# A change to a kernel

A Trainium2 kernel in raw Bass. Each change is traced through the code before it is run; then its result is given, and at the end why.

## The inputs

From the reference program:

~~~python
kernel_name = 'mk_xattn_seq_d2_seqx_r4_954af4'
~~~

The reference program's inputs, by name, type and shape:

~~~text
x: float32 [16, 256, 512]
ctx_2048: float32 [16, 256, 512]
mask_1x1xSxS2_fc1: float32 [1, 1, 256, 256]
mask_Bx1xSxS2_ff1: float32 [16, 1, 256, 256]
L0_xattn_ln1_s: float32 [512]
L0_xattn_ln1_b: float32 [512]
L0_xattn_w_qkv: float32 [512, 1536]
L0_xattn_b_qkv: float32 [1536]
L0_xattn_w_ao: float32 [512, 512]
L0_xattn_b_ao: float32 [512]
L0_xattn_ln2_s: float32 [512]
L0_xattn_ln2_b: float32 [512]
L0_xattn_w_q: float32 [512, 512]
L0_xattn_b_q: float32 [512]
L0_xattn_w_kv: float32 [512, 1024]
L0_xattn_b_kv: float32 [1024]
L0_xattn_w_co: float32 [512, 512]
L0_xattn_b_co: float32 [512]
L0_xattn_ln3_s: float32 [512]
L0_xattn_ln3_b: float32 [512]
L0_xattn_w1: float32 [512, 2048]
L0_xattn_b1: float32 [2048]
L0_xattn_w2: float32 [2048, 512]
L0_xattn_b2: float32 [512]
L1_xattn_ln1_w: float32 [512]
L1_xattn_ln1_b: float32 [512]
L1_xattn_ln2_w: float32 [512]
L1_xattn_ln2_b: float32 [512]
L1_xattn_maa_x: float32 [512]
L1_xattn_maa_w: float32 [512]
L1_xattn_maa_k: float32 [512]
L1_xattn_maa_v: float32 [512]
L1_xattn_maa_r: float32 [512]
L1_xattn_maa_g: float32 [512]
L1_xattn_maa_w1: float32 [512, 160]
L1_xattn_maa_w2: float32 [5, 32, 512]
L1_xattn_time_decay: float32 [512]
L1_xattn_decay_w1: float32 [512, 64]
L1_xattn_decay_w2: float32 [64, 512]
L1_xattn_faaaa: float32 [32, 16, 1]
L1_xattn_Wr: float32 [512, 512]
L1_xattn_Wk: float32 [512, 512]
L1_xattn_Wv: float32 [512, 512]
L1_xattn_Wg: float32 [512, 512]
L1_xattn_Wo: float32 [512, 512]
L1_xattn_gn_w: float32 [512]
L1_xattn_gn_b: float32 [512]
L1_xattn_fmaa_k: float32 [512]
L1_xattn_fmaa_r: float32 [512]
L1_xattn_fWk: float32 [512, 512]
L1_xattn_fWr: float32 [512, 512]
L1_xattn_fWv: float32 [512, 512]
~~~

## The kernel

This version passes the check below. Parts that the changes do not touch are left out, as marked.

~~~python
from contextlib import ExitStack
import numpy as np
from concourse import mybir
F32 = mybir.dt.float32
F32R = mybir.dt.float32r
ALU = mybir.AluOpType
ACT = mybir.ActivationFunctionType
AX = mybir.AxisListType.X
P = 128
B, T, C = 16, 256, 512
KC = C // P
TC = T // P
NH, HD = 16, 32
HPC = P // HD
FF = 4 * C
FC = FF // P
RH, RS = 32, 16
DM, NMIX = 32, 5
DD = 64
# ... lines 20 to 32 left out
class Units:
    def __init__(self, uses):
        self.uses = uses
        self.at = {name: i for i, (name, _, _) in enumerate(uses)}
        self.per = {}
        self.order = {}
        for name, _, reader in uses:
            self.per[reader] = self.per.get(reader, 0) + 1
            self.order[name] = self.per[reader]
    def filled(self, it, name):
        return it * len(self.uses) + (self.at[name] + 1)
# ... lines 44 to 61 left out
def layernorm_stats(nc, x, stats, mv, ve):
    for tc in range(TC):
        nc.vector.bn_stats(stats[:, tc, :], x[:, tc, :])
    nc.vector.drain()
    for tc in range(TC):
        nc.vector.bn_aggr(mv[:, tc, :], stats[:, tc, :])
    nc.vector.drain()
    return nc.vector.tensor_scalar(ve[:, :], mv[:, :, 1], EPS, None, ALU.add)
def layernorm_apply(nc, x, mv, rstd, xhat):
    for tc in range(TC):
# ... lines 72 to 77 stand in the diff
    B_Q, B_K, B_V = ("b_q", "b_qx"), ("b_k", "b_kx"), ("b_v", "b_vx")
    SELF, CROSS = 0, 1
    LT = 3
    FILLS = {0: ["q3"], 1: ["k2"], 2: ["k3"], 3: ["ctx2"], 4: ["ctx3", "v0"], 5: ["v1"], 6: ["out0", "encT0"], 7: ["lnT0", "lnT1"], 8: ["encT1"], 9: ["out1", "q0"], 10: ["k0"], 11: ["ctx0", "q1"], 12: ["k1"], 13: ["q2"], 14: ["ctx1"]}
    AT = {"xb": 1, "root": 4, "stats": 4, "apply": 6}
    SPLIT_AT = {"q": (2, 3, 7, 8), "k": (2, 3, 4, 5), "v": (10, 11, 12, 13), "o": (12, 13, 14, 15)}
    PART = {"attn": ("k2", "q3", "k3", "v0", "v1", "ctx0", "ctx1"), "lag": ("ctx2", "ctx3", "out0", "out1"),
            "front": ("encT0", "encT1", "lnT0", "lnT1", "q0", "k0", "q1", "k1", "q2")}
    PART_OF = {name: part for part, names in PART.items() for name in names}
    SHIFT = {"attn": 0, "lag": -1, "front": 1}
    units = Units([(name, i % 4, "act" if name in ("lnT0", "lnT1", "v0", "v1") else "dve")
                   for i, name in enumerate(name for n in range(NH) for name in FILLS.get(n, []))])
    with ExitStack() as ctx:
        def sb(name, *shape, dtype=F32):
            return ctx.enter_context(nc.sbuf_tensor(tag + name, list(shape), dtype))
        def split(name, *shape):
            return sb(name + "_high", *shape, dtype=F32R), sb(name + "_low", *shape, dtype=F32R)
        def sem(name):
            return ctx.enter_context(nc.semaphore(tag + name))
        x_in = w["x_in"]
        xb = sb("xb", P, TC, C)
        lnT = sb("lnT", P, KC, T)
        ln_parts = split("ln", P, KC, T)
        enc = sb("enc", P, TC, C)
        src_parts = (ln_parts, split("enc", P, KC, T))
        parts_qk = sb("parts_qk", P, 2, 4, 2, T, dtype=F32R)
        HIGH, LOW = {"q": 1, "k": 2}, {"q": 0, "k": 3}
        SLOTS = (slice(1, 3), slice(1, 4, 2), slice(0, 3, 2))
# ... lines 106 to 112 stand in the diff
        t = sb("t", P, 2, TC, T)
        prob = sb("prob", P, 4, TC, T)
        probT = sb("probT", P, 2 * HPC, TC, T)
        raw = sb("raw", P, 3, 2, C)
        stage = {"q": prob[:, :, :, :].rearrange("p c s t -> p c (s t)"),
                 "k": probT[:, 0:KC, :, :].rearrange("p c s t -> p c (s t)"),
                 "v": probT[:, KC:2 * KC, :, :].rearrange("p c s t -> p c (s t)"),
                 "o": raw[:, 0:2, :, :].rearrange("p a c n -> p (a c) n")}
        HALVES = [(name, i) for name in "kqvo" for i in range(2)]
# ... lines 122 to 124 left out
        stats = sb("stats", P, TC, 6)
# ... lines 126 to 131 left out
        ps_t = ctx.enter_context(nc.psum_tensor(tag + "ps_t", [P, 2, TC, T], F32))
        row_loaded, x_loaded, xb_loaded = sem("row_loaded"), sem("x_loaded"), sem("xb_loaded")
        enc_loaded, mask_loaded, out_stored = sem("enc_loaded"), sem("mask_loaded"), sem("out_stored")
        mask_released = sem("mask_released")
        filled = sem("filled")
        emptied = {"act": sem("emptied_act"), "dve": sem("emptied_dve")}
        stats_ready, rstd_ready, xhat_ready = sem("stats_ready"), sem("rstd_ready"), sem("xhat_ready")
        xb_ready, out_ready = sem("xb_ready"), sem("out_ready")
        weight_loaded, half_loaded = {n: sem("loaded_" + n) for n in weights}, [sem(f"half_loaded_{i}") for i in range(3)]
        weight_high, weight_split = sem("weight_high"), {n: sem("split_" + n) for n in weights}
        high_ready, ln_split, qk_split = sem("high_ready"), sem("ln_split"), sem("qk_split")
        stacked = [sem(f"stacked_{g}") for g in range(HPC)]
# ... lines 144 to 149 stand in the diff
        weights_d = {"q": ((d["w_qkv"], 0), (d["w_q"], 0)), "k": ((d["w_qkv"], 1), (d["w_kv"], 0)),
                     "v": ((d["w_qkv"], 2), (d["w_kv"], 1)), "o": ((d["w_ao"], 0), (d["w_co"], 0))}
        def head(k, h):
            return k * NH + (h + 1)
        def behind(k, n, lag):
# ... lines 155 to 160 stand in the diff
        QK = [name for name in SPLIT if name[0] in "qk"]
        LATE = len([name for name in QK if PART_OF[name] == "attn"])
        def high_done(k, name):
            return (k + 1) * len(SPLIT) + (SPLIT.index(name) + 1)
        def iterations(engine, body):
            body(-1, {"front": SELF})
            body(0, {"attn": SELF, "front": SELF})
            with engine.Fori(1, B - 1) as k:
                body(k, {"attn": SELF, "lag": SELF, "front": SELF})
            body(B - 1, {"attn": SELF, "lag": SELF, "front": CROSS})
            body(B, {"attn": CROSS, "lag": SELF, "front": CROSS})
            with engine.Fori(B + 1, 2 * B - 1) as k:
                body(k, {"attn": CROSS, "lag": CROSS, "front": CROSS})
            body(2 * B - 1, {"attn": CROSS, "lag": CROSS})
            body(2 * B, {"lag": CROSS})
        def quarter(name, c, phase):
            high, low = [x[:, c, :] for x in weights[name]]
# ... lines 178 to 183 stand in the diff
            return [(name, SPLIT_AT[name].index(n)) for name in names
                    if isinstance(k, int) and k == meet[name] and n in SPLIT_AT[name]]
        with nc.Block() as block:
            @block.sync
            def _(sp):
                def matrix(name, phase):
                    src, third = weights_d[name][phase]
                    return src.rearrange("(c p) n -> p c n", p=P)[:, :, third * C:(third + 1) * C]
                def load_weight(name):
                    sp.dma_start(stage[name], matrix(name, SELF)).then_inc(weight_loaded[name], 16)
                sp.sem_inc(out_stored, 16)
                sp.dma_start(x_in[:, :, :], x_d[0]).then_inc(x_loaded, 16)
                load_weight("q")
                sp.dma_start(w["ident"][:, :], d["ident"]).then_inc(dsem["ident"], 16)
                sp.dma_start(w["cols"][:, :], d["cols"]).then_inc(dsem["cols"], 16)
# ... lines 199 to 205 left out
                def stack_up(split, pair):
                    sp.wait_ge(qk_split, split)
# ... lines 208 to 216 left out
                def second_pair(k):
                    stack_up((k + 1) * 2 * KC, 1)
                def load_x(k, phase, buffer, loaded):
                    if phase == SELF:
                        src = x_d[k]
                    else:
                        sp.wait_ge(out_stored, 16 * (k - B) + 32)
                        src = x2_d[k - B]
                    sp.dma_start(buffer[:, :, :], src).then_inc(loaded, 16)
                def load_front(k, phase):
                    sp.wait_ge(filled, units.filled(k - 1, "lnT1"))
                    load_x(k, phase, x_in, x_loaded)
                    if phase == CROSS:
                        sp.wait_ge(filled, units.filled(k - 1, "encT1"))
                        sp.dma_start(enc[:, :, :], enc_d[k - B]).then_inc(enc_loaded, 16)
# ... lines 232 to 238 left out
                def store(k, phase):
                    sp.wait_ge(out_ready, k + 1)
                    dst = x2_d[k] if phase == SELF else x3_d[k - B]
                    sp.dma_start(dst, xb[:, :, :]).then_inc(out_stored, 16)
                def load_half(name, i):
                    at = HALVES.index((name, i))
                    if at < 3:
                        sp.wait_ge(weight_split["o"], KC)
                    else:
                        before, half = HALVES[at - 3]
                        sp.wait_ge(weight_split[before], KC + 2 * half + 2)
                    sp.dma_start(raw[:, at % 3, :, :], matrix(name, CROSS)[:, 2 * i:2 * i + 2, :]
                                 ).then_inc(half_loaded[at % 3], 16)
# ... lines 252 to 277 left out
                second_pair(B)
# ... lines 279 to 282 left out
                with sp.Fori(B + 1, 2 * B - 1) as k:
                    load_front(k + 1, CROSS)
                    second_pair(k)
                    load_mask(k + 1)
# ... lines 287 to 295 stand in the diff
                sp.wait_ge(out_stored, (2 * B + 1) * 16)
            @block.gpsimd
            def _(pool):
                nc.gpsimd.memset(w["neghalf"][:, :], -0.5)
                nc.gpsimd.drain()
                def split_quarter(name, c, phase):
                    high, low, whole = quarter(name, c, phase)
                    if phase == SELF:
                        pool.wait_ge(weight_loaded[name], 16)
                    else:
                        pool.wait_ge(filled, units.filled(*LAST_USE[name]))
                        at = HALVES.index((name, c // 2))
                        pool.wait_ge(half_loaded[at % 3], 16 * (at // 3) + 16)
                    nc.gpsimd.tensor_copy(high, whole)
                    nc.gpsimd.drain()
                    nc.gpsimd.tensor_tensor(low, whole, high, ALU.subtract).then_inc(weight_split[name], 1)
                def body(k, parts):
                    for n in range(NH):
                        if n == AT["xb"] and "lag" in parts:
                            pool.wait_ge(xb_loaded, 16 * k)
                            nc.gpsimd.tensor_tensor(xb[:, :, :], xb[:, :, :],
                                                    row_out[:, parts["lag"], :].unsqueeze(1).to_broadcast([P, TC, C]),
                                                    ALU.add).then_inc(xb_ready, 1)
                        kk, h = behind(k, n, 1)
                        if ("lag" if n < 1 else "attn") in parts:
                            pool.wait_ge(rsum_ready, head(kk, h))
# ... lines 322 to 328 stand in the diff
                        for name, c in quarters_at(k, n, ("q", "v", "o")):
                            split_quarter(name, c, CROSS)
                    if isinstance(k, int) and k == -1:
# ... lines 332 to 337 left out
            def _(act):
                act.wait_ge(dsem["cols"], 16)
                act.sem_inc(emptied["act"], units.per["act"])
                def high_quarter(name, c, phase):
                    high, low, whole = quarter(name, c, phase)
                    if phase == SELF:
                        act.wait_ge(weight_loaded[name], 16)
                    else:
                        act.wait_ge(filled, units.filled(*LAST_USE[name]))
                        at = HALVES.index((name, c // 2))
                        act.wait_ge(half_loaded[at % 3], 16 * (at // 3) + 16)
                    nc.scalar.copy(high, whole).then_inc(weight_high, 1)
                for c in range(KC):
                    high_quarter("q", c, SELF)
                def move(k, name, phase):
# ... lines 353 to 355 left out
                    if name[:-1] == "encT":
                        act.wait_ge(filled, units.filled(k + 1, name))
                        nc.scalar.copy(src_parts[phase][0][:, 2 * i:2 * i + 2, :], two).then_inc(high_ready, 1)
                    elif name[:-1] == "lnT":
                        act.wait_ge(filled, units.filled(k + 1, name))
# ... lines 361 to 367 left out
                    elif name[0] == "v":
                        act.wait_ge(filled, units.filled(k + 1, name))
                        nc.scalar.copy(v[:, i, :], u).then_inc(emptied["act"], 1)
                    elif name[0] in "qk":
                        act.wait_ge(filled, units.filled(k + 1, name))
# ... lines 373 to 375 left out
                    else:
                        act.wait_ge(filled, units.filled(k + 1, name))
                        nc.scalar.activation(ctx_parts[0][:, i, :], u[:, 0:T], ACT.Identity,
                                             bias=col(w["cols"], B_V[phase], i)).then_inc(high_ready, 1)
                def body(k, parts):
                    for n in range(NH):
# ... lines 382 to 389 left out
                        if ("lag" if n < LT else "attn") in parts:
                            act.wait_ge(pt_filled, head(kk, h))
                            g = h // HPC
                            if not first(kk) or g >= 2:
                                act.wait_ge(filled, units.filled(kk + 1, f"ctx{(g + 2) % 4}"))
                            nc.scalar.copy(probT[:, h % (2 * HPC), :, :], ps_t[:, h % 2, :, :]).then_inc(pt_copied, 1)
                        for name in FILLS.get(n, []):
# ... lines 397 to 400 left out
                            else:
                                nc.scalar.drain()
# ... lines 403 to 408 stand in the diff
                dve.sem_inc(emptied["dve"], units.per["dve"])
                def low_quarter(name, c, phase):
                    high, low, whole = quarter(name, c, phase)
                    dve.wait_ge(weight_high, KC * phase + c + 1)
                    nc.vector.tensor_tensor(low, whole, high, ALU.subtract).then_inc(weight_split[name], 1)
# ... lines 414 to 420 left out
                def move(k, name, parts):
# ... lines 422 to 430 left out
                    if name[:-1] == "lnT":
                        dve.wait_ge(emptied["act"], units.emptied(k + 1, name))
                        high, low = [x[:, 2 * i:2 * i + 2, :] for x in ln_parts]
                        nc.vector.tensor_tensor(low, lnT[:, 2 * i:2 * i + 2, :], high, ALU.subtract).then_inc(ln_split, 1)
                    elif name[:-1] == "encT":
                        dve.wait_ge(high_ready, high_done(k, name))
                        high, low = [x[:, 2 * i:2 * i + 2, :] for x in src_parts[phase]]
                        nc.vector.tensor_tensor(low, u.rearrange("p (a n) -> p a n", a=2), high,
                                                ALU.subtract).then_inc(emptied["dve"], 1)
                    elif name[:-1] == "out":
                        if i == 0:
                            dve.wait_ge(xb_ready, k)
                        dve.wait_ge(filled, units.filled(k + 1, name))
                        nc.vector.tensor_tensor(xb[:, i, :], u, xb[:, i, :], ALU.add).then_inc(emptied["dve"], 1)
# ... lines 445 to 447 left out
                    else:
# ... lines 449 to 451 left out
                        else:
                            high, low = [parts_qk[:, i // 2, x[name[0]], i % 2, :] for x in (HIGH, LOW)]
                            bias = B_Q if name[0] == "q" else B_K
                        nc.vector.scalar_tensor_tensor(low, u[:, 0:T], col(w["cols"], bias[phase], i), high, ALU.add,
                                                       ALU.subtract).then_inc(emptied["dve"], 1)
# ... lines 457 to 459 left out
                def body(k, parts):
# ... lines 461 to 464 left out
                    for n in range(NH):
                        if "attn" in parts:
                            dve.wait_ge(s_filled, head(k, n))
                            if not first(k) or n >= 2:
# ... lines 469 to 477 left out
                        kk, h = behind(k, n, 1)
# ... lines 479 to 488 stand in the diff
                                for c in range(KC):
# ... lines 490 to 495 stand in the diff
                        move(k, name, parts)
                iterations(dve, body)
            @block.tensor
            def _(pe):
                pe.wait_ge(dsem["ident"], 16)
# ... lines 501 to 507 left out
                def fill(k, name, phase):
# ... lines 509 to 511 left out
                    if what in ("encT", "lnT"):
                        if what == "lnT":
                            pe.wait_ge(xhat_ready, k + 2)
                        else:
                            pe.wait_ge(enc_loaded, 16 * (k - B) + 32)
                        src = x_in if what == "lnT" else enc
# ... lines 518 to 522 left out
                    elif what in ("q", "k"):
                        if name == "q0":
                            pe.wait_ge(weight_split["q"], KC * (phase + 1))
                            pe.wait_ge(ln_split, 2 * k + 4)
                        if name == "k0":
                            pe.wait_ge(weight_split["k"], KC * (phase + 1))
                            if phase == CROSS:
                                pe.wait_ge(emptied["dve"], units.emptied(k + 1, "encT1"))
                        op = product(u[:, 0:T], [x[:, :, i * P:(i + 1) * P] for x in weights[what]],
                                     ln_parts if what == "q" else src_parts[phase])
                    elif what == "v":
                        if i == 0:
                            pe.wait_ge(weight_split["v"], KC * (phase + 1))
                        op = product(u, [x[:, :, i * P:(i + 1) * P] for x in src_parts[phase]], weights["v"])
                    elif what == "out":
                        if i == 0:
                            pe.wait_ge(weight_split["o"], KC * (phase + 1))
# ... lines 540 to 552 left out
                    op.then_inc(filled, 1)
                def body(k, parts):
                    for n in range(NH):
# ... lines 556 to 575 left out
                        for name in FILLS.get(n, []):
# ... lines 577 to 580 left out
                            else:
                                nc.tensor.drain()
                                pe.wait_ge(emptied[reader], value)
                                pe.sem_inc(filled, 1)
                iterations(pe, body)
def phase_b(nc, d, w, dsem):
    with ExitStack() as ctx:
        def sb(name, *shape, dtype=F32):
            return ctx.enter_context(nc.sbuf_tensor("b_" + name, list(shape), dtype))
        def split(name, *shape):
            return sb(name + "_high", *shape, dtype=F32R), sb(name + "_low", *shape, dtype=F32R)
        def sem(name):
            return ctx.enter_context(nc.semaphore("b_" + name))
        NU = FC // 2
        units = Units([(f"up{i}", i % 6, "act") for i in range(NU)] +
                      [("down0", 6, "dve"), ("lnT0", 2, "act"), ("lnT1", 3, "act"), ("down1", 7, "dve")])
        x_in = w["x_in"]
        xb = sb("xb", P, TC, C)
        x4 = sb("x4", P, TC, C)
        shared = sb("shared", P, 6, C * TC)
        lnT = shared[:, 0, :].rearrange("p (c n) -> p c n", c=KC)
        h, hh = [shared[:, i:i + 2, :].rearrange("p s (u a n) -> p (s u) a n", u=2, a=2) for i in (1, 3)]
# ... lines 603 to 609 stand in the diff
        rstd = sb("rstd", P, TC)
        row_b2 = sb("row_b2", P, C)
        ps = ctx.enter_context(nc.psum_tensor("b_ps", [P, 8, 512], F32))
        row_loaded, x_loaded, x4_stored = sem("row_loaded"), sem("x_loaded"), sem("x4_stored")
        weights_loaded = [sem(f"weights_loaded_{i}") for i in range(4)]
        weight_high, weight_split, ln_split = sem("weight_high"), sem("weight_split"), sem("ln_split")
        filled = sem("filled")
        emptied = {"act": sem("emptied_act"), "dve": sem("emptied_dve")}
        stats_ready, rstd_ready, xhat_ready = sem("stats_ready"), sem("rstd_ready"), sem("xhat_ready")
        xb_ready, x4_ready = sem("xb_ready"), sem("x4_ready")
        inner_ready, tanh_ready, gelu_ready = sem("inner_ready"), sem("tanh_ready"), sem("gelu_ready")
        gelu_high, gelu_split = sem("gelu_high"), sem("gelu_split")
# ... lines 622 to 649 stand in the diff
                    sp.dma_start(x_in[:, :, :], x_d[it + 1]).then_inc(x_loaded, 16)
                    sp.wait_ge(x4_ready, it + 1)
                    sp.dma_start(x4_d[it], x4[:, :, :]).then_inc(x4_stored, 16)
                sp.dma_start(xb[:, :, :], x_d[B - 1]).then_inc(x_loaded, 16)
                sp.wait_ge(filled, units.filled(B - 1, "lnT1"))
                sp.dma_start(x_in[:, :, :], x4_d[0]).then_inc(dsem["x_next"], 16)
                sp.wait_ge(x4_ready, B)
                sp.dma_start(x4_d[B - 1], x4[:, :, :]).then_inc(x4_stored, 16)
                sp.wait_ge(x4_stored, (B + 1) * 16)
            @block.gpsimd
            def _(pool):
# ... lines 661 to 686 stand in the diff
                def take_lnT(it):
                    for a in range(2):
                        name = f"lnT{a}"
                        act.wait_ge(filled, units.filled(it + 1, name))
# ... lines 691 to 695 left out
                        nc.scalar.copy(ln_parts[0][:, 2 * a:2 * a + 2, :],
                                       lnT[:, 2 * a:2 * a + 2, :]).then_inc(emptied["act"], 1)
                def item(it, last):
# ... lines 699 to 704 stand in the diff
                            for c in range(2):
                                bias = col(w["cols"], "b1", 2 * i + c)
# ... lines 707 to 712 stand in the diff
                            nc.scalar.activation(s, s, ACT.Tanh, scale=GELU_A).then_inc(tanh_ready, 1)
                        if i >= 2:
                            j = i - 2
                            act.wait_ge(gelu_ready, it * NU + (j + 1))
                            nc.scalar.copy(act_parts[0][:, 2 * j:2 * j + 2, :],
# ... lines 718 to 744 stand in the diff
                        dve.wait_ge(emptied["act"], units.emptied(it + 1, f"lnT{a}"))
                        high, low = [x[:, 2 * a:2 * a + 2, :] for x in ln_parts]
                        nc.vector.tensor_tensor(low, lnT[:, 2 * a:2 * a + 2, :], high, ALU.subtract).then_inc(ln_split, 1)
                def gelu(it):
                    for i in range(NU + 2):
                        if i < NU:
                            dve.wait_ge(emptied["act"], units.emptied(it + 1, f"up{i}"))
                            s = hh[:, i % 4, :, :]
# ... lines 753 to 758 stand in the diff
                            dve.wait_ge(tanh_ready, it * NU + i)
                            nc.vector.scalar_tensor_tensor(act2[:, j % 2, :, :], hh[:, j % 4, :, :], 1.0,
                                                           h[:, j % 4, :, :], ALU.add, ALU.mult).then_inc(gelu_ready, 1)
                        if i >= 2:
                            j = i - 2
                            dve.wait_ge(gelu_high, it * NU + (j + 1))
                            high, low = [x[:, 2 * j:2 * j + 2, :] for x in act_parts]
                            nc.vector.tensor_tensor(low, act2[:, j % 2, :, :], high, ALU.subtract).then_inc(gelu_split, 1)
                def item(it, last):
                    gelu(it)
                    normalise(it + 1)
                    for tc in range(TC):
                        name = f"down{tc}"
                        if tc == 0:
                            dve.wait_ge(xb_ready, it + 1)
                            dve.wait_ge(x4_stored, 16 * it + 16)
                        dve.wait_ge(filled, units.filled(it + 1, name))
                        nc.vector.scalar_tensor_tensor(x4[:, tc, :], ps[:, units.unit(name), :], 0.5, xb[:, tc, :],
                                                       ALU.mult, ALU.add).then_inc(emptied["dve"], 1)
                        if tc == 0 and not last:
# ... lines 779 to 789 stand in the diff
            def _(pe):
                def unit(it, name):
# ... lines 792 to 794 left out
                def triple(out, stationary, moving, start, stop):
                    (sh, sl), (mh, ml) = stationary, moving
                    nc.tensor.matmul(out, sh, mh, start=start, stop=False)
                    nc.tensor.matmul(out, sh, ml, start=False, stop=False)
                    return nc.tensor.matmul(out, sl, mh, start=False, stop=stop)
# ... lines 800 to 807 stand in the diff
                                                         x_in[:, tc, (2 * a + c) * P:(2 * a + c + 1) * P],
                                                         w["ident"][:, :])
                        op.then_inc(filled, 1)
# ... lines 811 to 824 stand in the diff
                                nc.tensor.drain()
                                pe.sem_inc(filled, 2)
                            else:
# ... lines 828 to 833 stand in the diff
                                        [x[:, m, :] for x in w2_parts], m == 0, m == FC - 1)
                        op.then_inc(filled, 1)
                pe.sem_inc(filled, NU + 1)
# ... lines 837 to 844 stand in the diff
    MIX = ("w", "k", "r", "v", "g")
# ... lines 846 to 848 left out
    AT = {"y": 1, "variance": 2, "root": 2, "norm": 2, "gate": 3, "ln2_root": 6, "ln2_norm": 8, "sxc": 8, "scale_k": 9, "scale_r": 11, "add_k": 9, "add_r": 9, "out": 15, "ln1_stats": 11, "ln1_root": 10, "ln1_norm": 12, "sx": 12, "scale_x": 14, "add_x": 13, "rk": 6}
# ... lines 850 to 864 left out
    units, units_0 = table(FILLS), table(FILLS_0)
# ... lines 866 to 876 left out
    with ExitStack() as ctx:
        def sb(name, *shape, dtype=F32):
            return ctx.enter_context(nc.sbuf_tensor("c_" + name, list(shape), dtype))
        def sem(name):
            return ctx.enter_context(nc.semaphore("c_" + name))
# ... lines 882 to 885 left out
        x_in = w["x_in"]
# ... lines 887 to 920 left out
        acc = ctx.enter_context(nc.psum_tensor("c_acc", [P, KC, T], F32))
        vb = ctx.enter_context(nc.psum_tensor("c_vb", [P, KC, T], F32))
        ps = ctx.enter_context(nc.psum_tensor("c_ps", [P, 4, 2 * T], F32))
        weights_loaded = {n: sem(n + "_loaded") for n in WEIGHTS_C}
# ... lines 925 to 929 left out
        x_loaded, x5_loaded, s0_loaded, out_stored = sem("x_loaded"), sem("x5_loaded"), sem("s0_loaded"), sem("out_stored")
        filled = sem("filled")
        emptied = {"act": sem("emptied_act"), "dve": sem("emptied_dve")}
        stats_ready = {n: sem(n + "_stats_ready") for n in norm}
        rstd_ready = {n: sem(n + "_rstd_ready") for n in norm}
        xhat_ready = {n: sem(n + "_xhat_ready") for n in norm}
# ... lines 936 to 957 left out
        def half(k, n, i):
            return k * 2 * RS + (2 * n + i + 1)
        def first(k):
            return isinstance(k, int) and k == 0
# ... lines 962 to 980 left out
        with nc.Block() as block:
            @block.sync
            def _(sp):
# ... lines 984 to 992 left out
                def load_weight(n):
                    dst = mix2[DD:2 * DD, 2, :] if n == "decay_w2" else w[n][0:P]
                    if n == "Wv":
                        dst = g2T[:, :, :, :].rearrange("p a (c b) n -> p (a c) (b n)", b=2)
# ... lines 997 to 1049 left out
            def _(pool):
# ... lines 1051 to 1058 left out
                def inverse_deviation(name, count):
                    _, mv, ve, rstd, shift = norm[name]
                    pool.wait_ge(stats_ready[name], count)
                    nc.gpsimd.tensor_tensor(rstd[:, :], ve[:, :], neghalf[:, :], ALU.pow)
                    nc.gpsimd.drain()
                    nc.gpsimd.tensor_tensor(shift[:, :], shift[:, :], rstd[:, :], ALU.mult).then_inc(rstd_ready[name], 1)
# ... lines 1065 to 1135 left out
            def _(act):
# ... lines 1137 to 1155 left out
                def late_weights():
                    act.wait_ge(weights_loaded["Wv"], 16)
                    staged = g2T[:, :, :, :].rearrange("p a (c b) n -> p (a c) (b n)", b=2)
                    for m in range(KC):
                        for i in range(4):
                            at = m * P + 32 * ((i + 2 * (m // 2)) % 4)
# ... lines 1162 to 1168 left out
                def normalise(name, src, dst):
                    _, _, _, rstd, shift = norm[name]
                    for tc in range(TC):
                        op = nc.scalar.activation(dst[:, tc, :], src[:, tc, :], ACT.Identity, bias=shift[:, tc:tc + 1],
                                                  scale=rstd[:, tc:tc + 1])
                    op.then_inc(xhat_ready[name], 1)
# ... lines 1175 to 1300 left out
            def _(dve):
# ... lines 1302 to 1309 left out
                def constants():
                    dve.wait_ge(consts_loaded, 16)
                    nc.vector.scalar_tensor_tensor(centre[:, :], same_in[:, :], -1.0 / RS, w["ident"][:, :], ALU.mult, ALU.add)
                    low, high = [w["ident"][:, i * 64:(i + 1) * 64].unsqueeze(2).to_broadcast([P, 64, RS]) for i in range(2)]
# ... lines 1314 to 1316 left out
                def begin_norm(name, src, tc):
                    stats, mv, ve, _, shift = norm[name]
# ... lines 1319 to 1473 left out
            def _(pe):
# ... lines 1475 to 1492 left out
                def weights(name):
# ... lines 1494 to 1519 left out
                def fill(k, name, other):
                    what, i = (name[:-1], int(name[-1])) if name not in ("t", "Xt") else ("t", 0)
                    u = channels(k, name)
                    if what in ("g", "k", "r", "v"):
                        m = MIX.index(what)
                        at = (MIX_0 if before(k, 0) else MIX).index(what)
# ... lines 1526 to 1598 left out
                def take(k, names, parts, par):
                    for name in names:
# ... lines 1601 to 1608 left out
                        else:
                            nc.tensor.drain()
                            pe.sem_inc(filled, 1)
                def broadcast_v(k, n, i, par):
# ... lines 1613 to 1615 left out
                    if not first(k) or n > 0:
                        pe.wait_ge(scanned, half(k, n - 1, i))
# ... lines 1618 to 1655 left out
WEIGHTS_C = {"maa_w1": (KC, NMIX * DM), "decay_w1": (KC, DD), "decay_w2": (C,), "Wk": (KC, C),
             "Wr": (KC, C), "Wv": (KC, C), "Wg": (KC, C), "Wo": (KC, C), "fWk": (KC, C),
             "fWr": (KC, C), "fWv": (KC, C)}
def build_program(nc, d, out):
    with ExitStack() as ctx:
        def sb(name, *shape):
            return ctx.enter_context(nc.sbuf_tensor("w_" + name, list(shape), F32))
        w = {"ident": sb("ident", P, P), "cols": sb("cols", P, NCOL), "neghalf": sb("neghalf", P, TC)}
        w["x_in"] = sb("x_in", P, TC, C)
        dsem = {n: ctx.enter_context(nc.semaphore("loaded_" + n)) for n in ("ident", "cols", "x_next")}
# ... lines 1666 to 1673 stand in the diff
    from concourse.bass_utils import run_bass_kernel_spmd
    g = {k: np.asarray(v) for k, v in inputs.items()}
    L0 = {k[9:]: v for k, v in g.items() if k.startswith("L0_xattn_")}
    L1 = {k[9:]: v for k, v in g.items() if k.startswith("L1_xattn_")}
    vectors = {
        "ln1_s": L0["ln1_s"], "ln1_b": L0["ln1_b"], "b_q": L0["b_qkv"][:C], "b_k": L0["b_qkv"][C:2 * C], "b_v": L0["b_qkv"][2 * C:],
        "ln2_s": L0["ln2_s"], "ln2_b": L0["ln2_b"], "b_qx": L0["b_q"], "b_kx": L0["b_kv"][:C], "b_vx": L0["b_kv"][C:],
# ... lines 1681 to 1683 left out
        "time_decay": L1["time_decay"], "faaaa": L1["faaaa"].reshape(C), "gn_w": L1["gn_w"], "gn_b": L1["gn_b"], "fmaa_k": L1["fmaa_k"],
# ... lines 1685 to 1721 left out
~~~

## The check

Each version is built for the chip and then run in the instruction-level simulator with its race detector on. The run must end, and the outputs must be finite and agree with the reference within bounds. A version can fail by a data race, a semaphore race, a deadlock, NaN or inf, wrong values, a read of memory that it has not written, or a refusal by the build. The simulator fills memory that was never written with NaN and refuses most reads of bytes that still belong to an earlier tile.

## Change 1, to the kernel above

~~~diff
--- before.py
+++ after.py
@@ -72,6 +72,8 @@
         last = nc.vector.tensor_scalar(xhat[:, tc, :], x[:, tc, :], mv[:, tc, 0:1], rstd[:, tc:tc + 1],
                                        ALU.subtract, ALU.mult)
     return last
+def flat_parts(x):
+    return x[:, :, :].rearrange("p c n -> p (c n)")
 def attentions(nc, d, w, dsem):
     tag = "a_"
     LN_S, LN_B = ("ln1_s", "ln2_s"), ("ln1_b", "ln2_b")
@@ -106,7 +108,9 @@
         stack = sb("stack", 3 * HD, 2, HPC, KC, T, dtype=F32R)
         v = sb("v", P, TC, C)
         ctx_parts = split("ctx", P, KC, T)
-        weights = {n: split("w_" + n, P, KC, C) for n in ("q", "k", "v", "o")}
+        weights = {n: [flat_parts(x)[:, i * KC * C:(i + 1) * KC * C].rearrange("p (c n) -> p c n", c=KC) for i in range(2)]
+                   for n, x in zip("qk", w["w1_first"])}
+        weights.update({n: split("w_" + n, P, KC, C) for n in ("v", "o")})
         mask_in = sb("mask_in", P, TC, T)
         mask = sb("mask", P, TC, T)
         mneg = sb("mneg", P, TC, T)
@@ -144,6 +148,7 @@
         s_filled, t_ready = sem("s_filled"), sem("t_ready")
         exp_done, rsum_ready, prob_ready = sem("exp_done"), sem("rsum_ready"), sem("prob_ready")
         pt_filled, pt_copied = sem("pt_filled"), sem("pt_copied")
+        w1_loaded, w1_high = [sem(f"w1_loaded_{c}") for c in range(KC)], sem("w1_high")
         x_d, x2_d, x3_d, enc_d = [d[n].rearrange("b (c p) n -> b p c n", p=P) for n in ("x", "x2", "x3", "ctx_2048")]
         mask_d = d["mask_cross"].rearrange("b o (c p) n -> b p (o c) n", p=P)
         self_d = d["mask_self"].rearrange("a o (c p) n -> p (a o c) n", p=P)
@@ -155,6 +160,8 @@
             return (k, n - lag) if n >= lag else (k - 1, n - lag + NH)
         def first(k):
             return isinstance(k, int) and k == 0
+        def normed(k, parts):
+            return "front" in parts or isinstance(k, int) and k == 2 * B - 1
         def present(name, parts):
             return PART_OF[name] in parts and not (name[:-1] == "encT" and parts["front"] == SELF)
         SPLIT = [name for n in range(NH) for name in FILLS.get(n, []) if name[:-1] in ("q", "k", "ctx", "encT")]
@@ -178,6 +185,13 @@
             if phase == SELF:
                 return high, low, stage[name][:, c, :]
             return high, low, raw[:, HALVES.index((name, c // 2)) % 3, c % 2, :]
+        W1_AT = (4, 5, 6, 7, 8, 9, 10, 11)
+        def w1_stage(c):
+            return raw[:, c, :, :] if c < 3 else enc[:, :, :]
+        def w1_eighths(k, n):
+            for i in [W1_AT.index(n)] if isinstance(k, int) and k == 2 * B - 1 and n in W1_AT else []:
+                high, low = [x[:, i // 2, i % 2 * C:i % 2 * C + C] for x in w["w1_first"]]
+                yield i, high, low, w1_stage(i // 2)[:, i % 2, :]
         LAST_USE = {"q": (B, "q3"), "k": (B, "k3"), "v": (B, "v1"), "o": (B + 1, "out1")}
         def quarters_at(k, n, names):
             meet = {"q": B - 1, "k": B - 1, "v": B - 1, "o": B}
@@ -287,9 +301,14 @@
                     store(k - 1, CROSS)
                     load_xb(k, CROSS)
                     first_pair(k + 1)
-                second_pair(2 * B - 1)
                 sp.wait_ge(filled, units.filled(2 * B - 1, "lnT1"))
                 sp.dma_start(x_in[:, :, :], x3_d[0]).then_inc(dsem["x_next"], 16)
+                for c in range(KC):
+                    if c == 3:
+                        sp.wait_ge(filled, units.filled(2 * B - 1, "encT1"))
+                    sp.dma_start(w1_stage(c), d["w1"].rearrange("(c p) (h a n) -> p c h a n", p=P, h=2, a=2)[:, c, 0, :, :]
+                                 ).then_inc(w1_loaded[c], 16)
+                second_pair(2 * B - 1)
                 store(2 * B - 2, CROSS)
                 load_xb(2 * B - 1, CROSS)
                 store(2 * B - 1, CROSS)
@@ -322,7 +341,7 @@
                             nc.gpsimd.tensor_tensor(prob[:, h % 4, :, :], prob[:, h % 4, :, :],
                                                     rsums[:, h, :].unsqueeze(2).to_broadcast([P, TC, T]),
                                                     ALU.mult).then_inc(prob_ready, 1)
-                        if n == AT["root"] and "front" in parts:
+                        if n == AT["root"] and normed(k, parts):
                             pool.wait_ge(stats_ready, k + 2)
                             nc.gpsimd.tensor_tensor(rstd[:, :], ve[:, :], w["neghalf"][:, :],
                                                     ALU.pow).then_inc(rstd_ready, 1)
@@ -403,6 +422,10 @@
                                 act.sem_inc(high_ready if name in SPLIT else emptied["act"], 1)
                         for name, c in quarters_at(k, n, ("k",)):
                             high_quarter(name, c, CROSS)
+                        for i, high, _, whole in w1_eighths(k, n):
+                            act.wait_ge(filled, units.filled(k + 1, "k3"))
+                            act.wait_ge(w1_loaded[i // 2], 16)
+                            nc.scalar.copy(high, whole).then_inc(w1_high, 1)
                 iterations(act, body)
             @block.vector
             def _(dve):
@@ -479,10 +502,13 @@
                         if ("lag" if n < 1 else "attn") in parts:
                             dve.wait_ge(exp_done, head(kk, h))
                             nc.vector.reciprocal(rsums[:, h, :], psums[:, h, :]).then_inc(rsum_ready, 1)
-                        if n == AT["stats"] and "front" in parts:
-                            dve.wait_ge(x_loaded, 16 * k + 32)
+                        if n == AT["stats"] and normed(k, parts):
+                            if "front" in parts:
+                                dve.wait_ge(x_loaded, 16 * k + 32)
+                            else:
+                                dve.wait_ge(dsem["x_next"], 16)
                             layernorm_stats(nc, x_in, stats, mv, ve).then_inc(stats_ready, 1)
-                        if n == AT["apply"] and "front" in parts:
+                        if n == AT["apply"] and normed(k, parts):
                             dve.wait_ge(rstd_ready, k + 2)
                             layernorm_apply(nc, x_in, mv, rstd, x_in).then_inc(xhat_ready, 1)
                             if isinstance(k, int) and k == -1:
@@ -490,6 +516,9 @@
                                     low_quarter("q", c, SELF)
                         for name, c in quarters_at(k, n - 1, ("k",)):
                             low_quarter(name, c, CROSS)
+                        for i, high, low, whole in w1_eighths(k, n - 1):
+                            dve.wait_ge(w1_high, i + 1)
+                            nc.vector.tensor_tensor(low, whole, high, ALU.subtract)
                         for name in FILLS.get(n - 1, []):
                             move(k, name, parts)
                     for name in FILLS.get(NH - 1, []):
@@ -603,7 +632,8 @@
         act2 = shared[:, 5, :].rearrange("p (u a n) -> p u a n", u=2, a=2)
         ln_parts = split("ln", P, KC, T)
         act_parts = split("act", P, FC, T)
-        w1_parts, w2_parts = split("w1", P, KC, FF), split("w2", P, FC, C)
+        HALF = FF // 2
+        w1_parts, w2_parts = (w["w1_first"], split("w1", P, KC, HALF)), split("w2", P, FC, C)
         stats = sb("stats", P, TC, 6)
         mv = sb("mv", P, TC, 2)
         ve = sb("ve", P, TC)
@@ -622,28 +652,37 @@
         x_d = d["x3"].rearrange("b (c p) n -> b p c n", p=P)
         x4_d = d["x4"].rearrange("b (c p) n -> b p c n", p=P)
         w1_d, w2_d = [d[n].rearrange("(c p) n -> p c n", p=P) for n in ("w1", "w2")]
-        HALF = FF // 2
-        pieces = [(w1_d[:, c, half * HALF:(half + 1) * HALF], [x[:, c, half * HALF:(half + 1) * HALF] for x in w1_parts])
-                  for half in range(2) for c in range(KC)]
+        pieces = [(w1_d[:, c, HALF:FF], [x[:, c, :] for x in w1_parts[1]]) for c in range(KC)]
         pieces += [(w2_d[:, 2 * i:2 * i + 2, :],
                     [x[:, 2 * i:2 * i + 2, :].rearrange("p c n -> p (c n)") for x in w2_parts])
                    for i in range(FC // 2)]
-        W1, W2 = range(2 * KC), range(2 * KC, 2 * KC + FC // 2)
+        W1, W2 = range(KC), range(KC, KC + FC // 2)
         def stage(i):
-            return shared[:, i % 4 + (1 if i in W2 else 0), :]
+            if i in W1:
+                return shared[:, 1 + i, :]
+            return [flat_parts(x4), flat_parts(xb), flat_parts(x_in), shared[:, 0, :]][i % 4]
+        def first(it):
+            return isinstance(it, int) and it == 0
+        def before_first(it):
+            return isinstance(it, int) and it < 0
         with nc.Block() as block:
             @block.sync
             def _(sp):
                 sp.sem_inc(x4_stored, 16)
                 sp.sem_inc(x_loaded, 16)
                 for i, (src, _) in enumerate(pieces):
-                    if i >= 4:
-                        sp.wait_ge(weight_split, i - 3 if i in W1 else i - 2)
+                    if i == KC + 2:
+                        sp.wait_ge(filled, units.filled(0, "lnT1"))
+                    if i == KC + 3:
+                        sp.wait_ge(ln_split, 2)
+                    if i >= KC + 4:
+                        sp.wait_ge(weight_split, i - 3)
                     dst = stage(i)
                     if i in W2:
                         dst = dst.rearrange("p (c n) -> p c n", c=2)
                     sp.dma_start(dst, src).then_inc(weights_loaded[i % 4], 16)
                 sp.dma_start(row_b2[:, :], d["rows"][ROWS.index("b2")].partition_broadcast(P)).then_inc(row_loaded, 16)
+                sp.wait_ge(weight_split, len(pieces))
                 with sp.Fori(0, B - 1) as it:
                     sp.wait_ge(filled, units.filled(it, "lnT1"))
                     sp.dma_start(xb[:, :, :], x_d[it]).then_inc(x_loaded, 16)
@@ -661,26 +700,23 @@
                 def inverse_deviation(k):
                     pool.wait_ge(stats_ready, k)
                     nc.gpsimd.tensor_tensor(rstd[:, :], ve[:, :], w["neghalf"][:, :], ALU.pow).then_inc(rstd_ready, 1)
-                inverse_deviation(1)
                 pool.wait_ge(row_loaded, 16)
                 with pool.Fori(0, B - 1) as it:
                     pool.wait_ge(x_loaded, 32 * it + 48)
                     nc.gpsimd.tensor_tensor(xb[:, :, :], xb[:, :, :],
                                             row_b2[:, :].unsqueeze(1).to_broadcast([P, TC, C]),
                                             ALU.add).then_inc(xb_ready, 1)
-                    inverse_deviation(it + 2)
+                    inverse_deviation(it + 1)
                 pool.wait_ge(x_loaded, 32 * B)
                 nc.gpsimd.tensor_tensor(xb[:, :, :], xb[:, :, :],
                                         row_b2[:, :].unsqueeze(1).to_broadcast([P, TC, C]),
                                         ALU.add).then_inc(xb_ready, 1)
-                inverse_deviation(B + 1)
+                inverse_deviation(B)
             @block.scalar
             def _(act):
-                def high_parts(which):
-                    for i in which:
-                        act.wait_ge(weights_loaded[i % 4], 16 * (i // 4 + 1))
-                        nc.scalar.copy(pieces[i][1][0], stage(i)).then_inc(weight_high, 1)
-                    act.wait_ge(weight_split, which[-1] + 1)
+                def high_part(i):
+                    act.wait_ge(weights_loaded[i % 4], 16 * (i // 4 + 1))
+                    nc.scalar.copy(pieces[i][1][0], stage(i)).then_inc(weight_high, 1)
                 act.sem_inc(emptied["act"], units.per["act"] + NU)
                 def halves(name):
                     return ps[:, units.unit(name), :].rearrange("p (a n) -> p a n", a=2)
@@ -699,6 +735,10 @@
                     for i in range(NU + 2):
                         if i < NU:
                             name = f"up{i}"
+                            if first(it) and i == 0:
+                                for j in W1:
+                                    high_part(j)
+                                act.wait_ge(weight_split, len(W1))
                             act.wait_ge(filled, units.filled(it + 1, name))
                             if i >= 4:
                                 act.wait_ge(gelu_ready, it * NU + (i - 3))
@@ -707,6 +747,8 @@
                                 nc.scalar.activation(h[:, i % 4, c, :], halves(name)[:, c, :], ACT.Identity, bias=bias)
                                 op = nc.scalar.activation(hh[:, i % 4, c, :], halves(name)[:, c, :], ACT.Square, bias=bias)
                             op.then_inc(emptied["act"], 1)
+                            if first(it):
+                                high_part(W2[i])
                         if 1 <= i <= NU:
                             act.wait_ge(inner_ready, it * NU + i)
                             s = hh[:, (i - 1) % 4, :, :]
@@ -718,27 +760,25 @@
                                            act2[:, j % 2, :, :]).then_inc(gelu_high, 1)
                     if not last:
                         take_lnT(it)
-                high_parts(W1)
                 take_lnT(-1)
-                high_parts(W2)
-                with act.Fori(0, B - 1) as it:
+                item(0, False)
+                with act.Fori(1, B - 1) as it:
                     item(it, False)
                 item(B - 1, True)
             @block.vector
             def _(dve):
                 dve.sem_inc(emptied["dve"], 2 * units.per["dve"])
-                def low_parts(which):
-                    for i in which:
-                        high, low = pieces[i][1]
-                        dve.wait_ge(weight_high, i + 1)
-                        nc.vector.tensor_tensor(low, stage(i), high, ALU.subtract).then_inc(weight_split, 1)
+                def low_part(i):
+                    high, low = pieces[i][1]
+                    dve.wait_ge(weight_high, i + 1)
+                    nc.vector.tensor_tensor(low, stage(i), high, ALU.subtract).then_inc(weight_split, 1)
                 def normalise(s):
-                    if isinstance(s, int):
-                        dve.wait_ge(dsem["x_next"], 32 if s == B else 16)
-                    if not isinstance(s, int) or s < B:
+                    if isinstance(s, int) and s == B:
+                        dve.wait_ge(dsem["x_next"], 32)
+                    else:
                         dve.wait_ge(x_loaded, 32 * s + 16)
                     layernorm_stats(nc, x_in, stats, mv, ve).then_inc(stats_ready, 1)
-                    dve.wait_ge(rstd_ready, s + 1)
+                    dve.wait_ge(rstd_ready, s)
                     layernorm_apply(nc, x_in, mv, rstd, x_in).then_inc(xhat_ready, 1)
                 def split_lnT(it):
                     for a in range(2):
@@ -753,6 +793,8 @@
                             nc.vector.tensor_scalar(s, s, GELU_B, 1.0, ALU.mult, ALU.add)
                             nc.vector.drain()
                             nc.vector.tensor_tensor(s, s, h[:, i % 4, :, :], ALU.mult).then_inc(inner_ready, 1)
+                            if first(it):
+                                low_part(W2[i])
                         if 1 <= i <= NU:
                             j = i - 1
                             nc.vector.drain()
@@ -779,11 +821,11 @@
                             split_lnT(it)
                     nc.vector.drain()
                     dve.sem_inc(x4_ready, 1)
-                normalise(0)
-                low_parts(W1)
                 split_lnT(-1)
-                low_parts(W2)
-                with dve.Fori(0, B - 1) as it:
+                for i in W1:
+                    low_part(i)
+                item(0, False)
+                with dve.Fori(1, B - 1) as it:
                     item(it, False)
                 item(B - 1, True)
             @block.tensor
@@ -800,8 +842,8 @@
                 def transposes(it):
                     for a in range(2):
                         u = unit(it, f"lnT{a}").rearrange("p (a n) -> p a n", a=2)
-                        if a == 0:
-                            pe.wait_ge(xhat_ready, it + 2)
+                        if a == 0 and not before_first(it):
+                            pe.wait_ge(xhat_ready, it + 1)
                         for c in range(2):
                             for tc in range(TC):
                                 op = nc.tensor.transpose(u[:, c, tc * P:(tc + 1) * P],
@@ -811,14 +853,15 @@
                 def item(it, last):
                     pe.wait_ge(ln_split, 2 * it + 2)
                     for i in range(NU):
+                        if first(it) and i == NU // 2:
+                            pe.wait_ge(weight_split, len(W1))
                         u = unit(it, f"up{i}").rearrange("p (a n) -> p a n", a=2)
                         for a in range(2):
                             at = (2 * i + a) * P
                             for c in range(KC):
-                                op = triple(u[:, a, :], [x[:, c, at:at + P] for x in w1_parts],
+                                op = triple(u[:, a, :], [x[:, c, at % HALF:at % HALF + P] for x in w1_parts[at // HALF]],
                                             [x[:, c, :] for x in ln_parts], c == 0, c == KC - 1)
                         op.then_inc(filled, 1)
-                    pe.wait_ge(weight_split, len(pieces))
                     for tc in range(TC):
                         if tc == 1:
                             if last:
@@ -828,6 +871,8 @@
                                 transposes(it)
                         u = unit(it, f"down{tc}")
                         for m in range(FC):
+                            if first(it) and tc == 0 and m % 2 == 0:
+                                pe.wait_ge(weight_split, len(W1) + m // 2 + 1)
                             if tc == 0 and m % 2 == 0:
                                 pe.wait_ge(gelu_split, it * NU + (m // 2 + 1))
                             op = triple(u, [x[:, m, tc * P:(tc + 1) * P] for x in act_parts],
@@ -837,8 +882,8 @@
                 transposes(-1)
                 nc.tensor.drain()
                 pe.sem_inc(filled, 1)
-                pe.wait_ge(weight_split, len(W1))
-                with pe.Fori(0, B - 1) as it:
+                item(0, False)
+                with pe.Fori(1, B - 1) as it:
                     item(it, False)
                 item(B - 1, True)
 def phase_c(nc, d, out, w, dsem):
@@ -1666,8 +1711,10 @@
         d["x2"] = nc.dram_tensor("x2", (B, T, C), F32, kind="Internal").ap()
         d["x3"] = nc.dram_tensor("x3", (B, T, C), F32, kind="Internal").ap()
         d["x4"] = nc.dram_tensor("x4", (B, T, C), F32, kind="Internal").ap()
-        attentions(nc, d, w, dsem)
-        phase_b(nc, d, w, dsem)
+        with ExitStack() as first:
+            w["w1_first"] = [first.enter_context(nc.sbuf_tensor("w1_first_" + n, [P, KC, FF // 2], F32R)) for n in ("high", "low")]
+            attentions(nc, d, w, dsem)
+            phase_b(nc, d, w, dsem)
         phase_c(nc, d, out, w, dsem)
 def kernel(**inputs):
     import concourse.bacc as bacc
~~~

### Trace

1. The diff, in order.
- `flat_parts` flattens a `[P, c, n]` tensor.
- Weights `q`, `k` become views of `w["w1_first"]`.
- New semaphores `w1_loaded[0..3]` and `w1_high`; new helper `normed`.
- `w1_stage` and `w1_eighths` stage w1's first half in `raw` and `enc`.
- sync: `second_pair(2B-1)` moves behind the `x_in` load and four w1 loads.
- pool, ACT, DVE: one more layernorm and eight w1 splits in body 2B-1.
- Phase b: `w1_parts` in two halves, 12 `pieces`, new `stage`, new DMA waits, W2 splits inside item 0, layernorm counts lowered by one, item 0 peeled.
- `build_program`: two F32R tensors `[P, 4, 1024]` around both phases.

2. Space. The four q/k tensors held 4 x 8 KiB = 32 KiB; `w1_first` holds 2 x 16 KiB. In phase b w1 was 64 KiB and is now 32 + 32. There is no growth.

3. Views. `flat_parts(x)` has 4096 columns, cut into two runs of 2048 and regrouped to `[P, 4, 512]`. Both parts of q lie in the high tensor, both parts of k in the low one. They do not overlap, and their first writers are still the quarter splits.

4. Could w1 overwrite q or k weights still in use? In body 2B-1, `q3` is at n=0, `k2` at n=1, `k3` at n=2. ACT does `act.wait_ge(filled, units.filled(k + 1, "k3"))` before each high copy, from n=4. MATMULs complete in program order, so q3 is finished too. DVE waits `w1_high >= i + 1`, which inherits this order. The wait on k3 closes it.

5. Could the w1 loads overwrite live staging? sync first waits `filled(2B-1, "lnT1")`, set in body 2B-2. PE has by then passed `weight_split["q"]`, `["k"]`, `["v"]` and `["o"]` at `KC * 2`, so every split that reads `raw` has ended. `enc` waits for encT1 of the same body, its last transpose. The source `[:, c, 0, :, :]` is `[P, 2, 512]`, as is each stage. Each load has its own semaphore, waited on at 16.

6. Does the moved `second_pair(2B-1)` block anyone in a ring? The waits now ahead of it are met in body 2B-2, and body 2B-1 is where that pair is completed. Nothing in body 2B-2 needs it, so no cycle forms.

7. Extra layernorm. DVE waits `x_next >= 16`, then stats_ready goes from 2B to 2B+1. pool waits k+2 = 2B+1, and DVE waits rstd_ready 2B+1 before writing `x_in`. The `x_in` load itself waited for lnT1, so its old readers are done. The last xhat increment has no PE wait in this block; the end of the block stands between it and `transposes(-1)`.

8. Phase b counts. PE adds NU+1 = 9 to `filled`, and the two transposes make 11 = `units.filled(0, "lnT1")`. Item 0 has DVE `normalise(1)` waiting x_loaded 48 (16 + two loads), stats_ready 1, rstd_ready 1, xhat_ready 1; PE waits `it + 1` = 1. At it=15 all are 16, with x_next 32. The counts agree.

9. Phase b staging data. W1 pieces 0..3 use `shared` slots 1..4, which hold h and hh. ACT waits `weight_split >= 4` before the first h write. W2 pieces 4..11 go to x4, xb, x_in and slot 0. Piece 6 waits for the transposes, piece 7 for both `ln_split` increments, and piece 8 for `weight_split >= 5`, meaning piece 4 is split. sync waits for 12 before it refills xb. The bytes are protected.

10. PE on the first trip: up0..up3 use columns below 1024, in `w1_parts[0]`. At i=4 it waits 4. down0 at m=0 waits 5, at m=14 waits 12. DVE makes each W2 split in `gelu` beside the matching ACT copy, so no wait is circular.

11. Do the loads keep one semaphore per transfer in flight? Every piece uses `.then_inc(weights_loaded[i % 4], 16)`. Before, `if i >= 4: sp.wait_ge(weight_split, i - 3 ...)` held piece 4 until piece 0 had landed and been split. Now the conditions are `i == KC + 2`, `i == KC + 3` and `i >= KC + 4`, i.e. 6, 7 and 8 up. Pieces 4 and 5 have no wait.

12. Running it: sync issues pieces 0, 1, 2, 3, 4, 5 back to back. Pieces 0 and 4 both raise `weights_loaded[0]`; pieces 1 and 5 both raise `weights_loaded[1]`. For piece 0 ACT waits `weights_loaded[0] >= 16`. The Trainium skill's DMA page says each transfer's increment arrives as separate engine completions, that completion is not FIFO per issuing engine, and that two DMAs in flight on one semaphore can let the earlier wait pass with data missing. Some increments of piece 4 can thus stand in for piece 0's.

13. Does another wait separate them? Piece 6 waits `filled >= 11`, which comes from `transposes(-1)` and involves no weight load; it says nothing about piece 2. Piece 7 waits `ln_split >= 2`, from `split_lnT(-1)`, which on DVE precedes every `low_part`; it says nothing about piece 3. So all four semaphores have two loads in flight. From piece 8, `weight_split >= 5` covers pieces 0 and 4.

14. Is such sharing harmless in the surrounding code? The xb and x_in loads both raise `x_loaded`, but pool waits 32·it+48 and DVE 32·s+16, each the total of both. Here ACT waits at 16 with 32 possible, a partial total. The comparison does not excuse it.

15. Weighing. The riskiest data accesses (w1 over q/k, W2 over x_in and lnT) are ordered. The fault is the wait of 16 on `weights_loaded[0]`, which increments of two unordered DMAs can meet. Because pieces 0 and 4 are issued with nothing between them, the pattern exists on every schedule. A stale read of `shared` could follow from it, but the ambiguous wait comes first. The forecast is a semaphore race; what remains uncertain is whether the detector regards loads of one queue as ordered.

Verdict before the run: it fails with a semaphore race (chance of passing: 17 in 100).

### Result

The version failed with a semaphore race.

~~~text
SemaphoreRace: Activation (I-6164) waits for semaphore $152 b_weights_loaded_0 >= 16, which can be met by SP (I-6074) (incremented it to 16) and also by SP (I-6078) (incremented it to 32): on hardware the wait may pass after either.
~~~

## Trying a fix

Step 12 found this: Activation's wait for 16 on `b_weights_loaded_0` is for piece 0 (I-6074), and piece 4 (I-6078) also raises it. Eight semaphores separate pieces 0 to 7 and keep the early loads; piece 8 already waits for five splits.

~~~diff
--- before.py
+++ after.py
@@ -642,5 +642,5 @@
         ps = ctx.enter_context(nc.psum_tensor("b_ps", [P, 8, 512], F32))
         row_loaded, x_loaded, x4_stored = sem("row_loaded"), sem("x_loaded"), sem("x4_stored")
-        weights_loaded = [sem(f"weights_loaded_{i}") for i in range(4)]
+        weights_loaded = [sem(f"weights_loaded_{i}") for i in range(8)]
         weight_high, weight_split, ln_split = sem("weight_high"), sem("weight_split"), sem("ln_split")
         filled = sem("filled")
@@ -681,5 +681,5 @@
                     if i in W2:
                         dst = dst.rearrange("p (c n) -> p c n", c=2)
-                    sp.dma_start(dst, src).then_inc(weights_loaded[i % 4], 16)
+                    sp.dma_start(dst, src).then_inc(weights_loaded[i % 8], 16)
                 sp.dma_start(row_b2[:, :], d["rows"][ROWS.index("b2")].partition_broadcast(P)).then_inc(row_loaded, 16)
                 sp.wait_ge(weight_split, len(pieces))
@@ -716,5 +716,5 @@
             def _(act):
                 def high_part(i):
-                    act.wait_ge(weights_loaded[i % 4], 16 * (i // 4 + 1))
+                    act.wait_ge(weights_loaded[i % 8], 16 * (i // 8 + 1))
                     nc.scalar.copy(pieces[i][1][0], stage(i)).then_inc(weight_high, 1)
                 act.sem_inc(emptied["act"], units.per["act"] + NU)
~~~

Pieces 0 to 7 each have a semaphore alone. Pieces 8 to 11 reuse 0 to 3, but sync first waits for 5 to 8 splits, which follow Activation's waits on pieces 0 to 3; the counts become 16 and 32. Staging bytes are unchanged. Four more semaphores are a small risk. The main doubt is a second fault in item 0 that the race hid, though its split and buffer waits recount cleanly. Chance of passing: 86 in 100.

The patched version passed the check.

The pass confirms that the first 16 on each of the eight semaphores comes from one load only; the patched version was not run on a chip. It cures the fault and keeps the early loads, at the price of four more semaphores. "Pieces 0 to 7 each have a semaphore alone" is wrong as worded: pieces 0 to 3 share theirs with 8 to 11, after ACT's first waits.

## Why change 1 failed

A DMA load's increment that a wait for other loads on its semaphore does not count must be ordered after that wait or after the increments that it counts. Piece 4's is ordered after neither: sync issues it with no wait after piece 0, and the Trainium skill's DMA page says that completion is not FIFO per issuing engine. In the passing kernel `if i >= 4: sp.wait_ge(weight_split, ...)` held each reuse until the earlier piece was split. By that page a chip could meet the fault too: `high_part(0)` could copy stale bytes. That was not run on a chip.

The trace in hindsight. Steps 11 and 12 decided it, and both hold. The counts hold when recounted: 12 pieces; thresholds 6, 7 and 8; piece 8 waits for `weight_split` 5; `filled` reaches 9 + 2 = 11; `w1_first` is 2 x 16 KiB.

The result settles step 15's doubt: the detector does not take the increments of these two loads, both issued by SP, as ordered. Step 13's overlap of pieces 2 and 6, and of 3 and 7, follows from the code, but the message shows semaphore 0 alone. The patched version separates those pairs too. Step 6 rests partly on the left-out body of `stack_up`.

To carry over. When a change removes or delays the waits between staged DMA loads that take semaphores in rotation, check for each wait that any load on its semaphore that it does not count is issued after that wait, or after the loads that it counts have landed, even where the staging buffers are now separate. A wait for the total of all the loads in flight on its semaphore counts them all and is safe.
